# A change to a kernel

A Trainium2 kernel in raw Bass. Each change is traced through the code before it is run; then its result is given, and at the end why.

## The inputs

From the reference program:

~~~python
kernel_name = 'mk_flamingo_gated_d4_seqx_r8_41e615'
~~~

The reference program's inputs, by name, type and shape:

~~~text
x: float32 [4, 256, 256]
ctx_1024: float32 [4, 256, 128]
fside_BxSx2_0: float32 [4, 256, 2]
fside_BxS2xS2_0: float32 [4, 256, 256]
g_xattn: float32 [4]
g_ffn: float32 [4]
L0_xattn_in_proj_w: float32 [256, 128]
L0_xattn_conv_w: float32 [256, 4]
L0_xattn_conv_b: float32 [256]
L0_xattn_x_proj_w: float32 [40, 256]
L0_xattn_dt_proj_w: float32 [256, 8]
L0_xattn_dt_proj_b: float32 [256]
L0_xattn_A_log: float32 [256, 16]
L0_xattn_D: float32 [256]
L0_ffn_A: float32 [8, 64, 256]
L0_ffn_B: float32 [8, 256, 64]
L0_ffn_Wr: float32 [8, 256]
L0_ffn_br: float32 [8]
L1_xattn_Wq: float32 [256, 2048]
L1_xattn_Wk: float32 [128, 2048]
L1_xattn_Wv: float32 [128, 2048]
L1_xattn_Wo: float32 [2048, 256]
L1_xattn_gq: float32 [128]
L1_xattn_gk: float32 [128]
L1_ffn_w_gate: float32 [1024, 256]
L1_ffn_w_up: float32 [1024, 256]
L1_ffn_w_down: float32 [256, 1024]
L2_xattn_Wq: float32 [256, 256]
L2_xattn_Wkv: float32 [128, 512]
L2_xattn_Wout: float32 [256, 256]
L2_xattn_bout: float32 [256]
L2_ffn_gate_w: float32 [8, 256]
L2_ffn_w_up: float32 [8, 1024, 256]
L2_ffn_w_down: float32 [8, 256, 512]
L3_ffn_gate_w: float32 [256, 768]
L3_ffn_up_w: float32 [256, 768]
L3_ffn_down_w: float32 [768, 256]
L3_ffn_gate_scale: float32 [768]
L3_ffn_up_scale: float32 [768]
L3_ffn_down_scale: float32 [256]
~~~

## The kernel

This version passes the check below. Parts that the changes do not touch are left out, as marked.

~~~python
from contextlib import ExitStack
import numpy as np
import concourse.bass as bass
from concourse import mybir
ALU = mybir.AluOpType
ACT = mybir.ActivationFunctionType
AX = mybir.AxisListType
F32 = mybir.dt.float32
BF16 = mybir.dt.bfloat16
F16 = mybir.dt.float16
P = 128
NB, SEQ, DM = 4, 256, 256
NT = NB * SEQ // P
NTOK = NB * SEQ
DC = DM // P
CTX = 128
# ... lines 17 to 25 left out
class Core:
    def __init__(self, nc, ctx, dram):
        self.nc, self.dram = nc, dram
        sb = lambda name, shape, dt=F32: ctx.enter_context(nc.sbuf_tensor(name, shape, dt))
        self.X = sb("X", [P, NT, DM])
# ... lines 31 to 40 left out
        self.bank = ctx.enter_context(nc.psum_tensor("bank", [P, 8, HALF], F32))
# ... lines 42 to 52 left out
class Stage:
    def __init__(self, core, name):
        self.core, self.nc, self.name = core, core.nc, name
# ... lines 56 to 68 left out
    def sb(self, name, shape, dt=F32):
        return self.stack.enter_context(self.nc.sbuf_tensor(f"{self.name}_{name}", shape, dt))
    def sem(self, name):
        self.core.semaphores.append(self.nc.alloc_semaphore(name=f"{self.name}_{name}"))
        return self.core.semaphores[-1]
    def norm_vector(self, dve):
        c = self.core
        halves = [range(h * NT // 2, (h + 1) * NT // 2) for h in range(2)]
        for tiles in halves:
            for t in tiles:
                dve.bn_stats(c.stats[:, t, :], c.X[:, t, :]).then_inc(self.stats_done, 1)
# ... lines 80 to 82 left out
        for h, tiles in enumerate(halves):
# ... lines 84 to 87 left out
            for t in tiles:
                dve.tensor_scalar(c.xn[:, t, :], c.X[:, t, :], c.meanvar[:, t, 0:1], c.rstd[:, t:t + 1],
# ... lines 90 to 113 left out
def stage_setup(core):
    nc, d = core.nc, core.dram
    with core.stage("setup") as s:
# ... lines 117 to 119 left out
        with nc.Block() as block:
            @block.sync
            def _(sp):
                sp.dma_start(core.X[:, :, :], d["x"].rearrange("(t p) d -> p t d", p=P)).then_inc(loaded, 16)
# ... lines 124 to 140 left out
def stage_store(core):
    nc, d = core.nc, core.dram
    with core.stage("store") as s:
        stored = s.sem("stored")
        with nc.Block() as block:
            @block.sync
            def _(sp):
                sp.dma_start(d["out"].rearrange("(t p) d -> p t d", p=P), core.X[:, :, :]).then_inc(stored, 16)
                sp.wait_ge(stored, 16)
def stage_ssm(core):
    nc, d = core.nc, core.dram
    NS, TAPS, DR = 16, 4, 8
    CC = 2
    PAD = TAPS - 1
    with core.stage("ssm") as s:
        w_in, ctxT = s.sb("w_in", [P, CC * P]), s.sb("ctxT", [P, NTOK])
# ... lines 157 to 163 left out
        padded = s.sb("padded", [P, CC, NB, SEQ + PAD])
# ... lines 165 to 171 left out
        decay = s.sb("decay", [P, 2, NB, SEQ])
# ... lines 173 to 179 left out
        names = ("in_done", "pad_ready", "padded_zero", "conv_done", "u_ready", "bc_done", "dt1_done", "dt1_copied",
                 "dt2_done", "pre_ready", "abs_done", "e_ready", "small_known", "delta_ready", "soft", "a_exp",
                 "a_ready", "step", "parts_hi",
                 "parts_ready", "du_ready", "b_done", "b_copied", "c_done", "decay_ready", "drive_ready", "scanned",
                 "seen_ready", "summed", "silu_z_done", "y_ready", "y_turned", "added")
        S = {n: s.sem(n) for n in names}
        bank = core.bank
        gate = core.gates[:, 0:1]
        two = lambda a: a.rearrange("p (h n) -> p h n", h=2)
        with nc.Block() as block:
            @block.sync
            def _(sp):
                for dst, n in ((ctxT, "ctxT"), (w_in, "l0x_in"), (w_dt2, "l0x_dt2")):
# ... lines 193 to 196 left out
            def _(pe):
                pe.wait_ge(w_s, 4 * 16)
                for k in range(CC):
                    for h in range(2):
                        last = pe.matmul(bank[:, 2 * k + h, :], w_in[:, k * P:(k + 1) * P],
                                         ctxT[:, h * HALF:(h + 1) * HALF], start=True, stop=True)
# ... lines 203 to 256 left out
                for t in range(NT):
# ... lines 258 to 261 left out
                    for k in range(CC):
                        last = pe.transpose(bank[:, t % 4, k * P:(k + 1) * P],
                                            seen[:, k, b * SEQ + h * P:b * SEQ + (h + 1) * P], core.ident[:, :])
                    last.then_inc(S["y_turned"], 1)
            @block.scalar
            def _(act):
                act.wait_ge(S["padded_zero"], 1)
                for k in range(CC):
                    act.wait_ge(S["in_done"], k + 1)
                    for h in range(2):
                        last = act.copy(padded[:, k, 2 * h:2 * h + 2, PAD:PAD + SEQ],
# ... lines 273 to 302 left out
                def decays(n):
                    for k in range(CC):
                        await_count(act, S["scanned"], CC * n + (k - 1))
                        act.activation(decay[:, k, :, 1:SEQ], delta[:, k, :].rearrange("p (b n) -> p b n", b=NB)[:, :, 1:SEQ],
# ... lines 307 to 339 left out
            def _(dve):
                steps = [0]
                def chain(ins):
                    steps[0] += 1
                    ins.then_inc(S["step"], 1)
                    dve.wait_ge(S["step"], steps[0])
                dve.wait_ge(w_s, 4 * 16)
                dve.wait_ge(S["padded_zero"], 2)
                for k in range(CC):
                    dve.wait_ge(S["pad_ready"], k + 1)
                    out = conv[:, k, :].rearrange("p (b n) -> p b n", b=NB)
                    tap = lambda j: padded[:, k, :, j:j + SEQ]
# ... lines 352 to 413 left out
                for t in range(NT):
                    dve.wait_ge(S["y_turned"], t + 1)
                    dve.scalar_tensor_tensor(core.X[:, t, :], bank[:, t % 4, 0:DM], gate, core.X[:, t, :],
                                             ALU.mult, ALU.add).then_inc(S["added"], 1)
def one_hot_max(dve, s, chain, e, m, rank8, rank, top, hot):
# ... lines 419 to 421 left out
    chain(dve.tensor_reduce(top, rank, AX.X, ALU.max))
    chain(dve.tensor_tensor(hot, rank, wide(top), ALU.is_equal))
def stage_lora_moe(core):
# ... lines 425 to 428 left out
    with core.stage("lora") as s:
# ... lines 430 to 439 left out
        bank = core.bank
        lgp = bank[:, 4, 0:NT * NE].rearrange("p (t e) -> p t e", e=NE)
        gate = core.gates[:, 4:5]
        with nc.Block() as block:
# ... lines 444 to 502 left out
            def _(dve):
                links = [0]
                def chain(ins):
                    links[0] += 1
                    ins.then_inc(chained, 1)
                    dve.wait_ge(chained, links[0])
# ... lines 509 to 514 left out
                chain(dve.tensor_reduce(m1[:, :], lg[:, :, :], AX.X, ALU.max))
                dve.tensor_tensor(lg[:, :, :], lg[:, :, :], wide(m1[:, :]), ALU.subtract).then_inc(shifted, 1)
                dve.wait_ge(exps, 1)
                dve.tensor_reduce(total[:, :], e8[:, :, :], AX.X, ALU.add)
                chain(dve.tensor_reduce(emax[:, :], e8[:, :, :], AX.X, ALU.max))
# ... lines 520 to 523 left out
                def add(t):
                    dve.wait_ge(out_done, t + 1)
                    dve.scalar_tensor_tensor(core.X[:, t, :], bank[:, 5 + t % 2, 0:DM], gate, core.X[:, t, :],
# ... lines 527 to 538 left out
def stage_attention_16(core):
    nc, d = core.nc, core.dram
    NH, HD = 16, 128
# ... lines 542 to 546 left out
    with core.stage("a16") as s:
        ctxT, ctx_nat = s.sb("ctxT", [P, NTOK]), s.sb("ctx_nat", [P, NT, CTX])
# ... lines 549 to 551 left out
        wo, wq = s.sb("wo", [P, 2, DM]), s.sb("wq", [P, 2, DC, HD])
# ... lines 553 to 557 left out
        prob, total, inverse = s.sb("prob", [P, 2, 2, SEQ]), s.sb("total", [P, 2, 2]), s.sb("inverse", [P, 2, 2])
        p_hi, p_lo = s.sb("p_hi", [P, 2, 2, SEQ], F16), s.sb("p_lo", [P, 2, 2, SEQ], F16)
        mixT = s.sb("mixT", [P, 2, SEQ])
# ... lines 561 to 569 left out
        S = {n: s.sem(n) for n in names}
        bank = core.bank
        gate = core.gates[:, 1:2]
        with nc.Block() as block:
            @block.sync
            def _(sp):
                sp.dma_start(ctxT[:, :], d["ctxT"]).then_inc(in_s, 16)
# ... lines 577 to 582 left out
                def load_q(h, k):
                    sp.dma_start(wq[:, k, :, :], d["l1x_q"][bass.ds(h, 1)].rearrange("h (c p) n -> p (h c) n", p=P)
# ... lines 585 to 600 left out
            def _(pe):
# ... lines 602 to 604 left out
                def keys_of(i, k, m):
# ... lines 606 to 609 left out
                    pe.matmul(bank[:, 2 * k + m, :], wk[:, k, :], ctxT[:, m * HALF:(m + 1) * HALF], start=True, stop=True
# ... lines 611 to 621 left out
                def two_heads(i, first=False):
                    for k in range(2):
                        for m in range(2):
# ... lines 625 to 627 left out
                            elif k == 1:
                                sums_of(i, 0, 1)
                            elif not first:
# ... lines 631 to 640 left out
                def queries(n, i, m, p):
                    pe.wait_ge(wq_in[p], 16 * i + 16)
                    await_count(pe, S["q_logs"], n - 1)
                    for c in range(DC):
                        last = pe.matmul(bank[:, 6 + p, :], wq[:, p, c, :], core.xnT[:, c, m * HALF:(m + 1) * HALF],
# ... lines 646 to 654 left out
                def scores(n, m, p, j):
# ... lines 656 to 658 left out
                    for q in range(2):
                        last = pe.matmul(bank[:, 2 + j, q * SEQ:(q + 1) * SEQ],
                                         query[:, p, (2 * j + q) * P:(2 * j + q + 1) * P],
                                         keys[:, bass.ds(n - NH * m, 1), b * SEQ:(b + 1) * SEQ].rearrange("p h n -> p (h n)"),
                                         start=True, stop=True)
                    last.then_inc(S["s_done"], 1)
                def turn(n, j):
# ... lines 666 to 668 left out
                    for kc in range(2):
                        for q in range(2):
                            last = pe.transpose(bank[:, 4, kc * SEQ + q * P:kc * SEQ + (q + 1) * P],
                                                prob[:, j, q, kc * P:(kc + 1) * P], core.ident[:, :])
                    last.then_inc(S["p_turned"], 1)
                def mix(n, m, j):
# ... lines 675 to 678 left out
                    for c, p, kc in products:
                        last = pe.matmul(bank[:, 5, 0:SEQ], c[:, 2 * (2 * m + j) + kc, :], p[:, j, kc, :],
# ... lines 681 to 731 left out
            def _(act):
# ... lines 733 to 748 left out
                def two_heads(i, first=False):
                    for k in range(2):
                        for m in range(2):
# ... lines 752 to 754 left out
                            elif k == 1:
                                key_factor(i, 0, 1)
                            elif not first:
# ... lines 758 to 780 left out
                def exps(n, p, j):
# ... lines 782 to 786 left out
                    for q in range(2):
                        last = act.activation(prob[:, j, q, :], bank[:, 2 + j, q * SEQ:(q + 1) * SEQ], ACT.Exp,
# ... lines 789 to 791 left out
                def bring_mix(n, j):
# ... lines 793 to 795 left out
                    act.activation(mixT[:, j, :], bank[:, 5, 0:SEQ], ACT.Copy, scale=c_back[:, 0:1]).then_inc(S["mixT_ready"], 1)
# ... lines 797 to 828 left out
            def _(pool):
                pool.memset(ln_scale[:, :], LN_SCALE).then_inc(consts, 1)
                def normalise(n, j):
                    i = 2 * n + j
                    pool.wait_ge(S["inv_ready"], i + 1)
                    pool.tensor_tensor(prob[:, j, :, :], prob[:, j, :, :],
                                       inverse[:, j, :].unsqueeze(2).to_broadcast([P, 2, SEQ]), ALU.mult
                                       ).then_inc(S["p_ready"], 1)
                with pool.Fori(0, 2 * NH) as n:
                    for j in range(2):
                        normalise(n, j)
            @block.vector
            def _(dve):
# ... lines 842 to 855 left out
                dve.tensor_reduce(row_top[:, :], ctx_nat[:, :, :].rearrange("p t n -> p (t n)"), AX.X, ALU.max,
                                  apply_absolute_value=True).then_inc(S["row_topped"], 1)
# ... lines 858 to 875 left out
                def top(n, j):
# ... lines 877 to 879 left out
                    dve.tensor_reduce(bias[:, j, :], bank[:, 2 + j, :].rearrange("p (q n) -> p q n", q=2), AX.X, ALU.max,
# ... lines 881 to 908 left out
                def add(m):
                    dve.wait_ge(S["out_done"], 2 * NH * (m + 1))
                    for j in range(2):
                        for q in range(2):
                            t = 4 * m + 2 * j + q
                            last = dve.scalar_tensor_tensor(core.X[:, t, :], bank[:, j, q * DM:(q + 1) * DM], gate,
                                                            core.X[:, t, :], ALU.mult, ALU.add)
# ... lines 916 to 929 left out
def stage_bitnet(core):
# ... lines 931 to 936 left out
    with core.stage("bit") as s:
# ... lines 938 to 956 left out
        consts, sums, sums_out, tern_ready, step = (s.sem(n) for n in ("consts", "sums", "sums_out", "tern_ready", "step"))
# ... lines 958 to 961 left out
        w_scaled, tern_up = s.sem("w_scaled"), s.sem("tern_up")
# ... lines 963 to 965 left out
        bank = core.bank
        gate = core.gates[:, 5:6]
        half_bf = lambda b: bank[:, b, :].bitcast(BF16)
        with nc.Block() as block:
# ... lines 970 to 1096 left out
            def _(pool):
                pool_steps = [0]
                def chain(ins):
                    pool_steps[0] += 1
                    ins.then_inc(up_step, 1)
                    pool.wait_ge(up_step, pool_steps[0])
# ... lines 1103 to 1107 left out
                pool.wait_ge(w_scaled, 1)
# ... lines 1109 to 1117 left out
            def _(dve):
                steps = [0]
                def chain(ins):
                    steps[0] += 1
                    ins.then_inc(step, 1)
                    dve.wait_ge(step, steps[0])
# ... lines 1124 to 1128 left out
                def sum_sizes(i):
                    dve.wait_ge(loaded[i], 16)
                    dve.tensor_reduce(rowsum[:, i:i + 1], raw[i][:, :], AX.X, ALU.add, apply_absolute_value=True
                                      ).then_inc(sums, 1)
                def scales_of(a, b):
# ... lines 1134 to 1136 left out
                    dve.reciprocal(wback[:, a:b], wscale[:, a:b]).then_inc(w_scaled, 1)
# ... lines 1138 to 1143 left out
                chain(dve.tensor_reduce(amax[:, :], core.xn[:, :, :], AX.X, ALU.max, apply_absolute_value=True))
# ... lines 1145 to 1158 left out
                dve.wait_ge(w_scaled, 2)
                ternary(2)
                def butterflies(t):
# ... lines 1162 to 1173 left out
                    chain(dve.tensor_reduce(amax2[:, col], f0, AX.X, ALU.max, apply_absolute_value=True))
# ... lines 1175 to 1184 left out
                def add(t):
                    dve.wait_ge(out_done, t + 1)
                    dve.scalar_tensor_tensor(core.X[:, t, :], bank[:, 6, 0:DM], back2[:, t:t + 1], core.X[:, t, :],
# ... lines 1188 to 1195 left out
def stage_attention_32(core):
    nc, d = core.nc, core.dram
    NH, HD = 32, 8
    SCALE = float(HD) ** -0.5
    FREQS = (1.0, 0.01)
    PI = 3.1415925
    TURN_HI, TURN_LO = 6.28125, 2 * float(np.pi) - 6.28125
    EXPONENT = 0x7F800000
    TINY = 1e-30
    TOP = 2.0 ** 11
    XN_TOP = float(DM) ** 0.5
    SHIFT = 24
    SHIFT_ONE = 2.0 ** 13
    VW = HD + 1
    QUAD = 4
    ROWS = P // QUAD
    NQ = NH // QUAD
    NSTEP = NB * NQ
    AHEAD = 4
    NBLOCK = NSTEP // 2
    NSH = 4
    with core.stage("a32") as s:
        ctxT, wq, wkv, wout = s.sb("ctxT", [P, NTOK]), s.sb("wq", [P, DC, DM]), s.sb("wkv", [P, 2 * DM]), s.sb("wout", [P, DC, DM])
        bout = s.sb("bout", [P, DM])
        ident16 = s.sb("ident16", [P, P], F16)
        tall = s.sb("tall", [P, 4])
        bound, power, w_scale, exp_scale = s.sb("bound", [P, 2]), s.sb("power", [P, 2]), s.sb("w_scale", [P, 2]), s.sb("exp_scale", [P, 1])
        pos = s.sb("pos", [P, NT, 2])
        angle, turns, trig = (s.sb(n, [P, NT, 2, 4]) for n in ("angle", "turns", "trig"))
        cos8, sin8 = s.sb("cos8", [P, NT, HD]), s.sb("sin8", [P, NT, HD])
        straight, crossed = s.sb("straight", [P, 2, 2 * DM]), s.sb("crossed", [P, 2, 2 * DM])
        roped = s.sb("roped", [P, 2, 2 * DM])
        slots = s.sb("slots", [P, 2, 2, NH, ROWS], F16)
# ... lines 1229 to 1239 stand in the diff
                 "inv_done", "attn_ready", "attn_turned", "attnT_ready", "out_done", "bias_added", "added")
        S = {n: s.sem(n) for n in names}
        placed = [s.sem(f"placed{k}") for k in range(NSH)]
        bank = core.bank
# ... lines 1244 to 1250 stand in the diff
                sp.dma_start(wkv[:, :], d["l2x_kv"]).then_inc(S["w_in"], 16)
                sp.dma_start(ctxT[:, :], d["ctxT"]).then_inc(S["w_in"], 16)
                sp.dma_start(pos[:, :, :], d["pos"].rearrange("(t p) k -> p t k", p=P)).then_inc(S["pos_in"], 16)
                for dst, n in ((wq, "l2x_q"), (wout, "l2x_out")):
                    sp.dma_start(dst[:, :, :], d[n].rearrange("(c p) n -> p c n", p=P)).then_inc(S["w_in"], 16)
                sp.dma_start(bout[:, :], d["l2x_bout"].partition_broadcast(P)).then_inc(S["w_in"], 16)
                for n in range(NBLOCK):
                    b, u = n // (NQ // 2), 2 * (n % (NQ // 2))
                    sp.wait_ge(S["shift_ready"], n + 1)
                    for k in range(2):
                        sp.dma_start(q_stack[SHIFT:P:ROWS, u + k, b * SEQ:(b + 1) * SEQ],
                                     shift[QUAD * k:QUAD * (k + 1), n % NSH, :]).then_inc(placed[n % NSH], 16)
            @block.tensor
            def _(pe):
                s.norm_tensor(pe)
                pe.wait_ge(S["tall_ready"], 1)
                pe.matmul(bank[:, 7, 0:2], core.ones[:, :], bound[:, :], start=True, stop=True).then_inc(S["bounded"], 1)
                pe.wait_ge(s.xnT_ready, 4)
                pe.wait_ge(S["w_scaled"], 2)
                pe.wait_ge(S["ident16_ready"], 1)
                def project(t):
                    if t >= 2:
                        pe.wait_ge(S["crossed_r"], t - 1)
                        pe.wait_ge(S["v_ready"], t - 1)
                    for c in range(DC):
                        pe.matmul(bank[:, t % 2, 0:DM], core.xnT[:, c, t * P:(t + 1) * P], wq[:, c, :],
                                  start=c == 0, stop=c == DC - 1)
                    pe.matmul(bank[:, t % 2, DM:2 * DM], ctxT[:, t * P:(t + 1) * P], wkv[:, 0:DM], start=True, stop=True
                              ).then_inc(S["qk_done"], 1)
                    pe.matmul(bank[:, 2 + t % 2, 0:DM], ctxT[:, t * P:(t + 1) * P], wkv[:, DM:2 * DM], start=True, stop=True
# ... lines 1281 to 1304 left out
                def products(f, i, into):
                    b, u = f // NQ, f % NQ
                    rows = slice(ROWS * i, ROWS * (i + 1))
                    return [(bank[:, into, q * SEQ:(q + 1) * SEQ],
                             q_stack[rows, u, b * SEQ + q * P:b * SEQ + (q + 1) * P],
                             k_stack[rows, u, b * SEQ:(b + 1) * SEQ]) for q in range(2)]
                def find_pair(f, p):
# ... lines 1312 to 1314 left out
                    elif m >= 2:
                        pe.wait_ge(S["top_done"], m - 1)
                    first = 2 * (m % 2) if f < AHEAD else 0
                    heads = [products(f, 2 * p + j, first + j) for j in range(2)]
                    for q in range(2):
                        for j in range(2):
                            last = pe.matmul(heads[j][q][0], heads[j][q][1], heads[j][q][2], start=True, stop=True)
                    last.then_inc(S["found"], 1)
                def turn_tops(n):
                    pe.wait_ge(S["top_done"], 4 * (n + 1))
                    for q in range(2):
                        last = pe.transpose(bank[0:2 * QUAD, turned_bank(n), q * P:(q + 1) * P], tops[:, n % 3, q, :],
                                            core.ident[:, :])
                    last.then_inc(S["top_turned"], 1)
                def scores(f, p):
                    b, u = f // NQ, f % NQ
                    m = 2 * f + p
                    if m >= 2:
                        pe.wait_ge(S["exp_done"], m - 1)
                    for kt in range(2):
                        for j in range(2):
                            rows = slice(ROWS * (2 * p + j), ROWS * (2 * p + j + 1))
                            last = pe.matmul(bank[:, 2 + 2 * p + j, kt * SEQ:(kt + 1) * SEQ],
                                             k_stack[rows, u, b * SEQ + kt * P:b * SEQ + (kt + 1) * P],
                                             q_stack[rows, u, b * SEQ:(b + 1) * SEQ], start=True, stop=True)
                    last.then_inc(S["st_done"], 1)
                def weigh(f):
                    b, u = f // NQ, f % NQ
# ... lines 1343 to 1352 stand in the diff
                    for q in range(2):
                        last = pe.transpose(bank[:, 6 + f % 2, SEQ + q * P:SEQ + (q + 1) * P],
                                            outT[:, f % 2, q * P:(q + 1) * P], core.ident[:, :])
                    last.then_inc(S["quad_turned"], 1)
                for f in range(AHEAD):
                    for p in range(2):
                        find_pair(f, p)
                    if f % 2 == 1:
                        turn_tops(f // 2)
                for f in range(NSTEP):
# ... lines 1363 to 1386 stand in the diff
                def turn_out(t):
                    pe.wait_ge(S["attn_ready"], NQ * (t // 2 + 1))
                    if t >= 2:
                        pe.wait_ge(S["attnT_ready"], t - 1)
                    for c in range(DC):
                        last = pe.transpose(bank[:, t % 2, c * P:(c + 1) * P], attn[:, t, c * P:(c + 1) * P], core.ident[:, :])
                    last.then_inc(S["attn_turned"], 1)
                turn_out(0)
                for t in range(NT):
                    if t + 1 < NT:
                        turn_out(t + 1)
                    pe.wait_ge(S["attnT_ready"], t + 1)
                    if t >= 2:
                        pe.wait_ge(S["added"], t - 1)
                    for c in range(DC):
                        last = pe.matmul(bank[:, 2 + t % 2, 0:DM], attnT[:, t % 2, c, :], wout[:, c, :], start=c == 0, stop=c == DC - 1)
                    last.then_inc(S["out_done"], 1)
            @block.scalar
            def _(act):
                s.norm_scalar(act)
                act.copy(ident16[:, :], core.ident[:, :]).then_inc(S["ident16_ready"], 1)
# ... lines 1408 to 1414 stand in the diff
                def bring_values(t):
                    act.wait_ge(S["values_done"], t + 1)
                    act.copy(values[:, t, :, 0:HD], bank[:, 2 + t % 2, 0:DM].rearrange("p (h d) -> p h d", d=HD)
                             ).then_inc(S["v_ready"], 1)
                def high(t):
                    act.wait_ge(S["roped_ready"], t + 1)
                    if t >= 2:
                        act.wait_ge(S["turned32"], t - 1)
                    for k in range(2):
                        src = roped[:, t % 2, k * DM:(k + 1) * DM].rearrange("p (h d) -> p h d", d=HD)
                        dst = slots[:, t % 2, k, :, 0:3 * HD].rearrange("p h (r d) -> p h r d", d=HD)
                        dst = dst[:, :, 0:2, :] if k else dst[:, :, 0:3:2, :]
                        last = act.copy(dst, src.unsqueeze(2).to_broadcast([P, NH, 2, HD]))
                    last.then_inc(S["hi_ready"], 1)
                def bring_q(t):
                    act.wait_ge(S["turned32"], t + 1)
                    act.copy(q_stack[:, :, t * P:(t + 1) * P], half(4 + 2 * (t % 2)).rearrange("p (u n) -> p u n", u=NQ)
                             ).then_inc(S["q_stacked"], 1)
# ... lines 1433 to 1440 stand in the diff
                    if n >= NSH:
                        act.wait_ge(placed[n % NSH], 32 * (n // NSH))
                    act.activation(shift[:, n % NSH, :], bank[0:2 * QUAD, turned_bank(n), 0:SEQ], ACT.Copy,
# ... lines 1444 to 1452 stand in the diff
                    if f >= 2:
                        act.wait_ge(S["quad_turned"], f - 1)
                    act.copy(outT[:, f % 2, :], bank[:, 6 + f % 2, 0:SEQ]).then_inc(S["outT_ready"], 1)
                negate(0)
                negate(1)
                for f in range(NSTEP):
                    n = f // 2 + 1
                    if f % 2 == 0 and f >= 2 and n < NBLOCK:
# ... lines 1461 to 1468 stand in the diff
                    if t >= 2:
                        act.wait_ge(S["out_done"], t - 1)
                    act.copy(attnT[:, t % 2, :, :], bank[:, t % 2, 0:DM].rearrange("p (c n) -> p c n", c=DC)
                             ).then_inc(S["attnT_ready"], 1)
            @block.gpsimd
            def _(pool):
                pool.memset(slots[:, :, :, :, :].rearrange("p i k h n -> p (i k h n)").bitcast(mybir.dt.uint32), 0
                            ).then_inc(S["slots_clear"], 1)
                pool.wait_ge(S["slots_clear"], 1)
                pool.memset(slots[:, :, 1, :, SHIFT:SHIFT + 1], SHIFT_ONE).then_inc(S["slots_clear"], 1)
                pool.memset(values[:, :, :, HD:VW], 1.0).then_inc(S["values_one"], 1)
                def low(t):
                    pool.wait_ge(S["hi_ready"], t + 1)
                    for k in range(2):
                        src = roped[:, t % 2, k * DM:(k + 1) * DM].rearrange("p (h d) -> p h d", d=HD)
                        at = 2 if k else 1
                        last = pool.tensor_tensor(slots[:, t % 2, k, :, at * HD:(at + 1) * HD], src, slots[:, t % 2, k, :, 0:HD],
                                                  ALU.subtract)
                    last.then_inc(S["lo_ready"], 1)
                for t in range(NT):
                    pool.wait_ge(S["crossed_r"], t + 1)
                    if t >= 2:
                        pool.wait_ge(S["lo_ready"], t - 1)
                        pool.wait_ge(S["hi_ready"], t - 1)
                    pool.tensor_tensor(roped[:, t % 2, :], straight[:, t % 2, :], crossed[:, t % 2, :], ALU.add
                                       ).then_inc(S["roped_ready"], 1)
                    if t >= 1:
                        low(t - 1)
                low(NT - 1)
                pool.wait_ge(S["w_in"], 5 * 16)
                pool.wait_ge(s.xn_ready, NT)
                pool.tensor_scalar(bout[:, :], bout[:, :], gate, None, ALU.mult).then_inc(S["bias_added"], 1)
                pool.wait_ge(S["bias_added"], 1)
                pool.tensor_tensor(core.X[:, :, :], core.X[:, :, :], bout[:, :].unsqueeze(1).to_broadcast([P, NT, DM]), ALU.add
                                   ).then_inc(S["bias_added"], 1)
            @block.vector
            def _(dve):
                steps = [0]
                def chain(ins):
                    steps[0] += 1
                    ins.then_inc(S["step"], 1)
# ... lines 1510 to 1515 stand in the diff
                    ins = dve.tensor_scalar(sines[:, :, :, f], pos[:, :, :], FREQS[f], None, ALU.mult)
                chain(ins)
                chain(dve.tensor_scalar(angle[:, :, 1, :], angle[:, :, 0, :], float(np.pi) / 2, None, ALU.add))
                chain(dve.tensor_scalar(turns[:, :, :, :], angle[:, :, :, :], 0.5 / float(np.pi), ROUND, ALU.mult, ALU.add))
                chain(dve.tensor_scalar(turns[:, :, :, :], turns[:, :, :, :], ROUND, None, ALU.subtract))
# ... lines 1521 to 1534 stand in the diff
                chain(dve.tensor_scalar(bits, bits, EXPONENT, None, ALU.bitwise_and))
                chain(dve.reciprocal(w_scale[:, :], power[:, :]))
                dve.tensor_scalar(w_scale[:, :], w_scale[:, :], TOP, None, ALU.mult).then_inc(S["scaled"], 1)
                dve.tensor_scalar(power[:, :], power[:, :], 1.0 / TOP, None, ALU.mult).then_inc(S["step"], 1)
                steps[0] += 1
                dve.wait_ge(S["trig_done"], 1)
                pairs = lambda a: a.rearrange("p t (k two) -> p t k two", two=2)
                for e in range(2):
                    dve.tensor_copy(pairs(cos8[:, :, :])[:, :, :, e], trig[:, :, 1, :])
                    ins = dve.tensor_scalar(pairs(sin8[:, :, :])[:, :, :, e], trig[:, :, 0, :], (-1.0, 1.0)[e], None, ALU.mult)
                chain(ins)
                dve.scalar_tensor_tensor(exp_scale[:, :], power[:, 0:1], SCALE, power[:, 1:2], ALU.mult, ALU.mult)
                heads = lambda a: a.rearrange("p (h n) -> p h n", n=HD)
                wide = lambda a: a.unsqueeze(1).to_broadcast([P, 2 * NH, a.shape[-1]])
                at = lambda a, e: a.rearrange("p (h n two) -> p h n two", two=2, n=HD // 2)[:, :, :, e]
                def rotate(t):
                    if t >= 2:
                        dve.wait_ge(S["roped_ready"], t - 1)
                    dve.wait_ge(S["qk_done"], t + 1)
                    dve.tensor_tensor(heads(straight[:, t % 2, :]), heads(bank[:, t % 2, :]), wide(cos8[:, t, :]), ALU.mult)
                    for e in range(2):
                        last = dve.tensor_tensor(at(crossed[:, t % 2, :], e), at(bank[:, t % 2, :], 1 - e),
                                                 wide(sin8[:, t, :].rearrange("p (n two) -> p n two", two=2)[:, :, e]), ALU.mult)
                    last.then_inc(S["crossed_r"], 1)
                def bring_k(t):
                    dve.wait_ge(S["turned32"], t + 1)
                    dve.tensor_copy(k_stack[:, :, t * P:(t + 1) * P], half(5 + 2 * (t % 2)).rearrange("p (u n) -> p u n", u=NQ)
# ... lines 1562 to 1564 left out
                    if t >= 2:
                        bring_k(t - 2)
                bring_k(NT - 2)
                bring_k(NT - 1)
                def top_pair(f, p):
                    m = 2 * f + p
                    dve.wait_ge(S["found"], m + 1)
                    if f % 2 == 0 and p == 0 and f // 2 >= 3:
                        dve.wait_ge(S["top_turned"], f // 2 - 2)
                    first, at = QUAD * (f % 2) + 2 * p, 2 * (m % 2) if f < AHEAD else 0
                    dve.tensor_reduce(tops[:, f // 2 % 3, :, first:first + 2].rearrange("p q h -> p h q"),
                                      bank[:, at:at + 2, :].rearrange("p h (q n) -> p h q n", q=2),
                                      AX.X, ALU.max).then_inc(S["top_done"], 1)
                def normalise(f):
                    b, u = f // NQ, f % NQ
                    dve.wait_ge(S["quad_turned"], f + 1)
                    turned = bank[:, 6 + f % 2, SEQ:2 * SEQ].rearrange("p (q h n) -> p q h n", q=2, n=ROWS)
                    dve.reciprocal(inverse[:, f % 2, :, :], turned[:, :, :, HD]).then_inc(S["inv_done"], 1)
                    dve.wait_ge(S["inv_done"], f + 1)
                    dve.tensor_tensor(attn[:, 2 * b:2 * b + 2, u * ROWS:(u + 1) * ROWS].rearrange("p q (h n) -> p q h n", n=HD),
                                      turned[:, :, :, 0:HD],
                                      inverse[:, f % 2, :, :].unsqueeze(3).to_broadcast([P, 2, QUAD, HD]), ALU.mult
                                      ).then_inc(S["attn_ready"], 1)
                for f in range(AHEAD):
                    for p in range(2):
                        top_pair(f, p)
                for f in range(NSTEP):
# ... lines 1592 to 1601 stand in the diff
                for t in range(NT):
                    dve.wait_ge(S["out_done"], t + 1)
                    dve.scalar_tensor_tensor(core.X[:, t, :], bank[:, 2 + t % 2, 0:DM], gate, core.X[:, t, :],
                                             ALU.mult, ALU.add).then_inc(S["added"], 1)
def stage_moe(core):
    nc, d = core.nc, core.dram
    NE, FF = 8, 512
    JC = FF // P
    NTILE = (2 * NTOK + NE * (P - 1)) // P
    NSLOT = NTILE * P
    XBUF, YBUF = 3, 3
    with core.stage("moe") as s:
        wR, rank8 = s.sb("wR", [P, DC, NE]), s.sb("rank8", [P, NE])
        lg, e8, rest, rank, hot, hot2, place = (s.sb(n, [P, NT, NE]) for n in (
            "lg", "e8", "rest", "rank", "hot", "hot2", "place"))
        m1, emax, esec, top, total = (s.sb(n, [P, NT]) for n in ("m1", "emax", "esec", "top", "total"))
        share = s.sb("share", [P, 2, NT])
        chosen = s.sb("chosen", [P, NT, NE], BF16)
        before, ones_h = s.sb("before", [P, P], BF16), s.sb("ones_h", [P, P], BF16)
        tiles, ends, bases = (s.sb(n, [P, NE]) for n in ("tiles", "ends", "bases"))
        ones8 = s.sb("ones8", [P, NE])
        number, past = s.sb("number", [P, NTILE, NE]), s.sb("past", [P, NTILE, NE])
        owner_f, owner = s.sb("owner_f", [P, NTILE]), s.sb("owner", [P, NTILE], mybir.dt.int32)
        slot_f, slot = s.sb("slot_f", [P, 2, NT]), s.sb("slot", [P, 2, NT], mybir.dt.uint32)
        wup, wdn = s.sb("wup", [P, NE, DC * 2 * FF]), s.sb("wdn", [P, NE, JC * DM])
        xs, xT = s.sb("xs", [P, XBUF, DM]), s.sb("xT", [P, 2, DC, P])
        silu, act_f = s.sb("silu", [P, 2, FF]), s.sb("act_f", [P, 2, FF])
# ... lines 1629 to 1641 left out
        bank = core.bank
# ... lines 1643 to 1646 left out
        with nc.Block() as block:
# ... lines 1648 to 1795 left out
            def _(dve):
                links = [0]
                def chain(ins):
                    links[0] += 1
                    ins.then_inc(chained, 1)
                    dve.wait_ge(chained, links[0])
# ... lines 1802 to 1807 left out
                chain(dve.tensor_reduce(m1[:, :], lg[:, :, :], AX.X, ALU.max))
                dve.tensor_tensor(lg[:, :, :], lg[:, :, :], wide(m1[:, :]), ALU.subtract).then_inc(shifted, 1)
                dve.wait_ge(exps, 1)
                chain(dve.tensor_reduce(emax[:, :], e8[:, :, :], AX.X, ALU.max))
                one_hot_max(dve, s, chain, e8[:, :, :], emax[:, :], ranks, rank[:, :, :], top[:, :], hot[:, :, :])
                chain(dve.scalar_tensor_tensor(rest[:, :, :], hot[:, :, :], -2.0, e8[:, :, :], ALU.mult, ALU.add))
                chain(dve.tensor_reduce(esec[:, :], rest[:, :, :], AX.X, ALU.max))
# ... lines 1815 to 1832 left out
                dve.tensor_reduce(slot_f[:, 0, :], hot[:, :, :], AX.X, ALU.add)
                chain(dve.tensor_reduce(slot_f[:, 1, :], hot2[:, :, :], AX.X, ALU.add))
# ... lines 1835 to 1837 left out
                chain(dve.tensor_reduce(owner_f[:, :], past[:, :, :], AX.X, ALU.add))
# ... lines 1839 to 1857 left out
                for k in range(2):
                    for t in range(NT):
# ... lines 1860 to 1863 left out
                        dve.scalar_tensor_tensor(core.X[:, t, :], back[:, t, k, :], share[:, k, t:t + 1], core.X[:, t, :],
                                                 ALU.mult, ALU.add).then_inc(added, 1)
def stage_smooth_quant(core):
# ... lines 1867 to 1869 left out
    with core.stage("sq") as s:
# ... lines 1871 to 1889 left out
        wq = [s.sb(f"wq{r}", [P, NT, wide(r)], BF16) for r in range(2)]
# ... lines 1891 to 1894 left out
        scaled = s.sb("scaled", [P, 2, DM])
        w_in, c_in, step = s.sem("w_in"), s.sem("c_in"), s.sem("step")
        both = lambda n: [s.sem(f"{n}{r}") for r in range(2)]
# ... lines 1898 to 1905 left out
        bank = core.bank
# ... lines 1907 to 1911 left out
        with nc.Block() as block:
            @block.sync
            def _(sp):
                sp.dma_start(w_turn[0][:, :, :], d["l3x_wT"].rearrange("(c p) n -> p c n", p=P)).then_inc(w_in, 16)
                sp.dma_start(w_nat[0][:, :, :], d["l3x_w"].rearrange("(t p) n -> p t n", p=P)).then_inc(w_in, 16)
                sp.dma_start(w_turn[1][:, :, :], d["ctxT"].rearrange("(c p) n -> p c n", p=P)).then_inc(c_in, 16)
                sp.dma_start(w_nat[1][:, :, :], d["ctx"].rearrange("(t p) n -> p t n", p=P)).then_inc(c_in, 16)
            @block.tensor
            def _(pe):
                s.norm_tensor(pe)
                pe.wait_ge(s.xnT_ready, 4)
                def quantised(r):
# ... lines 1924 to 1930 left out
                    for ints, count, turned, dst, banks in ((x_int, 2, x_turned, xq, XB), (w_int, 1, w_turned, wq, WB)):
# ... lines 1932 to 1983 left out
            def _(pool):
                for r in range(2):
                    pool.wait_ge((w_in, c_in)[r], 2 * 16)
# ... lines 1987 to 1993 left out
            def _(dve):
                steps = [0]
                def chain(ins):
                    steps[0] += 1
                    ins.then_inc(step, 1)
                    dve.wait_ge(step, steps[0])
# ... lines 2000 to 2003 left out
                def quantised(r, turned_x):
                    C = CHUNKS[r]
                    chain(dve.tensor_reduce(amax_x[r][:, :], turned_x, AX.X, ALU.max, apply_absolute_value=True))
# ... lines 2007 to 2019 left out
                    for nat, scale, mult in ((x_nat[r], x_scale[r], x_mult[r]), (w_nat[r], w_scale[r], w_mult[r])):
                        if nat is w_nat[r]:
                            dve.wait_ge(w_smoothed[r], 1)
                        chain(dve.tensor_reduce(scale[:, :], nat[:, :, :], AX.X, ALU.max, apply_absolute_value=True))
# ... lines 2024 to 2034 left out
                    dve.tensor_scalar(wq[r][:, :, :], w_nat[r][:, :, :], ROUND, QMAX, ALU.subtract, ALU.min).then_inc(w_int[r], 1)
# ... lines 2036 to 2043 left out
                def weight_tops(r):
                    chain(dve.tensor_reduce(amax_w[r][:, :], w_turn[r][:, :, :].rearrange("p c (b n) -> p (c b) n", b=NB),
                                            AX.X, ALU.max, apply_absolute_value=True))
# ... lines 2047 to 2049 left out
                dve.wait_ge(w_in, 2 * 16)
# ... lines 2051 to 2059 left out
                for t in range(NT):
                    if t >= 2:
                        dve.wait_ge(times, t - 1)
                    rescale(1, t, scaled[:, t % 2, :]).then_inc(used[1], 1)
                    dve.wait_ge(used[1], t + 1)
                    dve.scalar_tensor_tensor(core.X[:, t, :], scaled[:, t % 2, :], gate, core.X[:, t, :],
                                             ALU.mult, ALU.add).then_inc(times, 1)
def stage_fp8_ffn(core):
# ... lines 2068 to 2073 left out
    with core.stage("fp8") as s:
# ... lines 2075 to 2085 left out
        scaled = s.sb("scaled", [P, 2, DM])
        loaded = [s.sem(f"loaded{i}") for i in range(3)]
        scales, halved, step, rounded = s.sem("scales"), s.sem("halved"), s.sem("step"), s.sem("rounded")
# ... lines 2089 to 2093 left out
        bank = core.bank
# ... lines 2095 to 2100 left out
        with nc.Block() as block:
# ... lines 2102 to 2190 left out
            def _(dve):
                steps = [0]
                def chain(ins):
                    steps[0] += 1
                    ins.then_inc(step, 1)
                    dve.wait_ge(step, steps[0])
# ... lines 2197 to 2231 left out
                for t in range(NT):
# ... lines 2233 to 2235 left out
                    dve.tensor_tensor(scaled[:, t % 2, :], bank[:, t // 2, (t % 2) * DM:(t % 2 + 1) * DM], ds[:, :],
                                      ALU.mult).then_inc(times, 1)
                    dve.wait_ge(times, t + 1)
                    dve.scalar_tensor_tensor(core.X[:, t, :], scaled[:, t % 2, :], gate, core.X[:, t, :],
# ... lines 2240 to 2242 left out
        core = Core(nc, ctx, dram)
# ... lines 2244 to 2251 left out
def _layouts(np, i):
    flat = lambda a: a.reshape(-1, a.shape[-1])
    T = lambda a: a.T
    return {
        "x": flat(i["x"]),
        "ctx": flat(i["ctx_1024"]),
        "ctxT": T(flat(i["ctx_1024"])),
# ... lines 2259 to 2295 left out
def _constants(np):
# ... lines 2297 to 2304 left out
    return {"row_of_ones": np.ones(32 * SEQ, bf16), "row_of_zeros": np.zeros(32 * SEQ, bf16),
# ... lines 2306 to 2308 left out
def kernel(**inputs):
# ... lines 2310 to 2323 left out
    return r.results[0]["out_0_dram"].reshape(NB, SEQ, DM)
~~~

## The check

Each version is built for the chip and then run in the instruction-level simulator with its race detector on. The run must end, and the outputs must be finite and agree with the reference within bounds. A version can fail by a data race, a semaphore race, a deadlock, NaN or inf, wrong values, a read of memory that it has not written, or a refusal by the build. The simulator fills memory that was never written with NaN and refuses most reads of bytes that still belong to an earlier tile. The race detector takes semaphore waits and drains, with what follows from them, as order. Queue order serves between TensorE's matmuls and transposes, except in the row-tile case below; on another engine it does not order a compute instruction's write after an earlier compute instruction's read, whatever the distance. It also counts as data races, when nothing orders them, two engines on one PSUM bank and 32-partition quadrant, reads included; two matmuls from different row tiles of one tiling mode into one bank and quadrant; and two Pool instructions in which different Q7 cores both read or both write the same 16 partitions, the cores being counted from each operand's start partition. A wait on an engine's compute instruction covers its earlier compute instructions. Most reads of SBUF or PSUM bytes last written under another tensor's name are refused, padding included.

## Change 1, to the kernel above

~~~diff
--- before.py
+++ after.py
@@ -1229,11 +1229,11 @@
         values = s.sb("values", [P, NT, NH, VW])
         q_stack, k_stack = s.sb("q_stack", [P, NQ, NTOK], F16), s.sb("k_stack", [P, NQ, NTOK], F16)
         tops, shift = s.sb("tops", [P, 3, 2, 2 * QUAD]), s.sb("shift", [2 * QUAD, NSH, SEQ], F16)
-        prob = s.sb("prob", [P, 4, 4, SEQ])
+        prob = s.sb("prob", [P, 6, 4, SEQ])
         outT = s.sb("outT", [P, 2, SEQ])
         inverse, attn = s.sb("inverse", [P, 2, 2, QUAD]), s.sb("attn", [P, NT, DM])
         attnT = s.sb("attnT", [P, 2, DC, P])
-        names = ("w_in", "pos_in", "step", "trig_done", "tall_ready", "bounded", "scaled", "w_scaled", "ident16_ready",
+        names = ("w_in", "pos_in", "step", "angles_ready", "trig_done", "tall_ready", "bounded", "scaled", "w_scaled", "ident16_ready",
                  "slots_clear", "values_one", "banks_clear", "qk_done", "values_done", "crossed_r", "roped_ready",
                  "hi_ready", "lo_ready", "v_ready", "turned32", "q_stacked", "k_stacked", "found", "top_done",
                  "top_turned", "shift_ready", "st_done", "exp_done", "av_done", "outT_ready", "quad_turned",
@@ -1244,7 +1244,7 @@
         half = lambda j: bank[:, j, :].bitcast(F16)
         gate = core.gates[:, 2:3]
         def turned_bank(n):
-            return 6 if n == 0 else 7
+            return 7 if n == 1 else 6
         with nc.Block() as block:
             @block.sync
             def _(sp):
@@ -1343,10 +1343,12 @@
                     pe.wait_ge(S["exp_done"], 2 * f + 2)
                     if f >= 2:
                         pe.wait_ge(S["attn_ready"], f - 1)
+                    if f % 2 == 0 and f // 2 + 2 < NBLOCK:
+                        pe.wait_ge(S["shift_ready"], f // 2 + 3)
                     for kt in range(2):
                         for i in range(QUAD):
                             last = pe.matmul(bank[ROWS * i:ROWS * i + VW, 6 + f % 2, 0:SEQ], values[:, 2 * b + kt, QUAD * u + i, :],
-                                             prob[:, 2 * (f % 2) + i // 2, 2 * (i % 2) + kt, :], start=kt == 0, stop=kt == 1)
+                                             prob[:, 2 * (f % 3) + i // 2, 2 * (i % 2) + kt, :], start=kt == 0, stop=kt == 1)
                     last.then_inc(S["av_done"], 1)
                 def turn_quad(f):
                     pe.wait_ge(S["outT_ready"], f + 1)
@@ -1363,24 +1365,22 @@
                     n = f // 2 + 1
                     if f % 2 == 0:
                         if f >= 2 and n < NBLOCK:
-                            if f >= 3:
-                                pe.wait_ge(S["attn_ready"], f - 2)
+                            if f >= 4:
+                                pe.wait_ge(S["attn_ready"], f - 3)
                             turn_tops(n)
                         pe.wait_ge(placed[f // 2 % NSH], 32 * (f // 2 // NSH + 1))
                     scores(f, 0)
                     if f + AHEAD < NSTEP:
                         find_pair(f + AHEAD, 0)
+                    if f >= 3:
+                        turn_quad(f - 3)
                     if f >= 2:
-                        turn_quad(f - 2)
-                    if f >= 1:
-                        if f % 2 == 0 and n < NBLOCK:
-                            pe.wait_ge(S["shift_ready"], n + 1)
-                        elif f == 1:
-                            pe.wait_ge(S["shift_ready"], 1)
-                        weigh(f - 1)
+                        weigh(f - 2)
                     scores(f, 1)
                     if f + AHEAD < NSTEP:
                         find_pair(f + AHEAD, 1)
+                turn_quad(NSTEP - 3)
+                weigh(NSTEP - 2)
                 turn_quad(NSTEP - 2)
                 weigh(NSTEP - 1)
                 turn_quad(NSTEP - 1)
@@ -1408,7 +1408,7 @@
                 act.wait_ge(S["scaled"], 1)
                 act.activation(wkv[:, 0:DM], wkv[:, 0:DM], ACT.Copy, scale=w_scale[:, 1:2]).then_inc(S["w_scaled"], 1)
                 act.activation(wq[:, :, :], wq[:, :, :], ACT.Copy, scale=w_scale[:, 0:1]).then_inc(S["w_scaled"], 1)
-                act.wait_ge(S["step"], 7)
+                act.wait_ge(S["angles_ready"], 1)
                 act.activation(trig[:, :, :, :], angle[:, :, :, :], ACT.Sin).then_inc(S["trig_done"], 1)
                 act.wait_ge(S["slots_clear"], 2)
                 act.wait_ge(S["values_one"], 1)
@@ -1433,8 +1433,9 @@
                 for t in range(NT):
                     bring_values(t)
                     high(t)
-                    if t >= 1:
-                        bring_q(t - 1)
+                    if t >= 2:
+                        bring_q(t - 2)
+                bring_q(NT - 2)
                 bring_q(NT - 1)
                 def negate(n):
                     act.wait_ge(S["top_turned"], n + 1)
@@ -1444,9 +1445,9 @@
                                    scale=-1.0 / SHIFT_ONE).then_inc(S["shift_ready"], 1)
                 def exps(f, p):
                     act.wait_ge(S["st_done"], 2 * f + p + 1)
-                    if f >= 2:
-                        act.wait_ge(S["av_done"], f - 1)
-                    act.activation(prob[:, 2 * (f % 2) + p, :, :], bank[:, 2 + 2 * p:4 + 2 * p, :].rearrange(
+                    if f >= 3:
+                        act.wait_ge(S["av_done"], f - 2)
+                    act.activation(prob[:, 2 * (f % 3) + p, :, :], bank[:, 2 + 2 * p:4 + 2 * p, :].rearrange(
                         "p j (t n) -> p (j t) n", t=2), ACT.Exp, scale=exp_scale[:, 0:1]).then_inc(S["exp_done"], 1)
                 def bring_quad(f):
                     act.wait_ge(S["av_done"], f + 1)
@@ -1461,8 +1462,9 @@
                         negate(n)
                     exps(f, 0)
                     exps(f, 1)
-                    if f >= 1:
-                        bring_quad(f - 1)
+                    if f >= 2:
+                        bring_quad(f - 2)
+                bring_quad(NSTEP - 2)
                 bring_quad(NSTEP - 1)
                 for t in range(NT):
                     act.wait_ge(S["attn_turned"], t + 1)
@@ -1510,6 +1512,13 @@
                     dve.wait_ge(S["step"], steps[0])
                 dve.memset(bank[:, 6:8, 0:SEQ], 0.0).then_inc(S["banks_clear"], 1)
                 s.norm_vector(dve)
+                dve.wait_ge(S["w_in"], 5 * 16)
+                dve.tensor_reduce(tall[:, 0:2], wq[:, :, :], AX.X, ALU.max, apply_absolute_value=True)
+                dve.tensor_reduce(tall[:, 2:3], wkv[:, 0:DM], AX.X, ALU.max, apply_absolute_value=True)
+                chain(dve.tensor_reduce(tall[:, 3:4], ctxT[:, :], AX.X, ALU.max, apply_absolute_value=True))
+                chain(dve.tensor_tensor(bound[:, 0:1], tall[:, 0:1], tall[:, 1:2], ALU.add))
+                dve.tensor_scalar(bound[:, 0:1], bound[:, 0:1], XN_TOP, None, ALU.mult)
+                dve.tensor_tensor(bound[:, 1:2], tall[:, 2:3], tall[:, 3:4], ALU.mult).then_inc(S["tall_ready"], 1)
                 dve.wait_ge(S["pos_in"], 16)
                 sines = angle[:, :, 0, :].rearrange("p t (k f) -> p t k f", f=2)
                 for f in range(2):
@@ -1521,14 +1530,7 @@
                 for c in (TURN_HI, TURN_LO):
                     chain(dve.scalar_tensor_tensor(angle[:, :, :, :], turns[:, :, :, :], -c, angle[:, :, :, :],
                                                    ALU.mult, ALU.add))
-                chain(dve.tensor_scalar(angle[:, :, :, :], angle[:, :, :, :], PI, -PI, ALU.min, ALU.max))
-                dve.wait_ge(S["w_in"], 5 * 16)
-                dve.tensor_reduce(tall[:, 0:2], wq[:, :, :], AX.X, ALU.max, apply_absolute_value=True)
-                dve.tensor_reduce(tall[:, 2:3], wkv[:, 0:DM], AX.X, ALU.max, apply_absolute_value=True)
-                chain(dve.tensor_reduce(tall[:, 3:4], ctxT[:, :], AX.X, ALU.max, apply_absolute_value=True))
-                chain(dve.tensor_tensor(bound[:, 0:1], tall[:, 0:1], tall[:, 1:2], ALU.add))
-                dve.tensor_scalar(bound[:, 0:1], bound[:, 0:1], XN_TOP, None, ALU.mult)
-                dve.tensor_tensor(bound[:, 1:2], tall[:, 2:3], tall[:, 3:4], ALU.mult).then_inc(S["tall_ready"], 1)
+                dve.tensor_scalar(angle[:, :, :, :], angle[:, :, :, :], PI, -PI, ALU.min, ALU.max).then_inc(S["angles_ready"], 1)
                 dve.wait_ge(S["bounded"], 1)
                 chain(dve.tensor_scalar(power[:, :], bank[:, 7, 0:2], TINY, None, ALU.max))
                 bits = power[:, :].bitcast(mybir.dt.uint32)
@@ -1592,10 +1594,11 @@
                     ahead = f + AHEAD < NSTEP
                     if ahead:
                         top_pair(f + AHEAD, 0)
-                    if f >= 2:
-                        normalise(f - 2)
+                    if f >= 3:
+                        normalise(f - 3)
                     if ahead:
                         top_pair(f + AHEAD, 1)
+                normalise(NSTEP - 3)
                 normalise(NSTEP - 2)
                 normalise(NSTEP - 1)
                 dve.wait_ge(S["bias_added"], 2)
~~~

### Trace

1. Hunks in order.
 - `prob` grows from 4 to 6 slot pairs, and `angles_ready` is a new name.
 - `turned_bank` gives bank 7 only for n=1, else bank 6.
 - `weigh` gains a `shift_ready` wait, and its `prob` index becomes `f % 3`.
 - The PE main loop runs `turn_quad(f-3)`, then `weigh(f-2)`. The guard of `turn_tops` is `attn_ready` f-3, and the tail is longer.
 - ACT waits for `angles_ready` in place of `step` 7.
 - ACT runs `bring_q(t-2)`, `exps` waits `av_done` f-2, and `bring_quad(f-2)` moves later.
 - DVE computes `tall` and `bound` before the angles; the clamp increments `angles_ready`.
 - DVE runs `normalise(f-3)`.

2. Space. `prob` goes from 16384 to 24576 bytes per partition. The printed tensors of this stage come to about 112 KiB with it: the stacks 32 KiB, `values` 9 KiB, `slots` 8 KiB, `straight`, `crossed` and `roped` 12 KiB, `attn` 8 KiB. Core's sizes are partly left out; its printed SBUF tensor, `X`, is 8 KiB. Nothing printed comes near the roughly 208 KiB that the Trainium skill on SBUF gives as usable.

3. Does a `prob` slot get overwritten early? `exps(3,p)` writes slot 0+p and waits `av_done` 1, so `weigh(0)` has finished. `exps(31,p)` writes slot pair 1 (31%3=1) and waits 29, hence `weigh(28)`, with 28%3=1. `weigh` reads `2 * (f % 3) + i // 2`, the same pair, after `exp_done` 2f+2. The distance is exact.

4. Bank 6 at `turn_tops`. NSTEP=32, NBLOCK=16.
 - f=2, n=2: it writes bank 6 with no `attn_ready` wait. The previous content is `turn_tops(0)`, read by `negate(0)`. PE waited `placed[0]` 32 at f=0, and those DMAs were issued after `shift_ready` 1. Ordered.
 - f=4, n=3: bank 6 was used by `weigh(0)`, `bring_quad(0)`, `turn_quad(0)` and `normalise(0)`. The wait `attn_ready` 1 covers `normalise(0)`, and through `quad_turned` and `outT_ready` the ACT read too.
 - f=28, n=15: the wait for 25 covers `normalise(24)`, the last even one before it. `weigh(26)` comes later in that step.

5. Can `weigh` overwrite tops that are not yet negated? `weigh(0)` at f=2 waits `shift_ready` 3, which is `negate(2)`. `weigh(26)` waits 16, the last. `weigh(28)` has 14+2<16 false, and no later transposed tops exist. Bank 7 held n=1: `weigh(1)` comes at f=3, after `placed[1]` was awaited at f=2, and that follows `shift_ready` 2. Both banks are guarded.

6. `weigh` against the readers of its own bank. `weigh(g)` for g≥2 waits `attn_ready` g-1, which is `normalise(g-2)` on the same bank. `turn_quad(g)` waits `outT_ready` g+1, so the ACT read of columns 0:SEQ is over before PE writes columns SEQ:2*SEQ. Between `weigh(g)` and `turn_quad(g)` PE issues scores, finds and, for even g, no `turn_tops`: the next one is two steps later. Odd g sits in bank 7, where only n=1 was turned. No two engines meet on one bank and quadrant.
 The accumulation bits: `start` at kt=0 clears each quadrant in turn, the four outputs lie in four quadrants, and nothing else with start enters between kt=0 and kt=1.

7. Do the queues cycle? Trip F=10.
 - PE `turn_tops(6)` needs `top_done` 28, the pair of frame 13, which DVE reads at step 9. It needs `attn_ready` 7, `normalise(6)`, also at DVE step 9 and fed by `turn_quad(6)` at PE step 9.
 - `scores(10,0)` needs `exps(9,0)`. `turn_quad(7)` needs `bring_quad(7)`, at ACT step 9 after `exps(9,1)`, which needs only `scores(9,1)` and `weigh(6)`.
 - `weigh(8)` needs `shift_ready` 7. ACT reaches `negate(6)` at the head of step 10, after `bring_quad(7)`, which needs `weigh(7)` from PE step 9.
 - ACT `bring_quad(8)` comes after `exps(10,1)`; PE runs `weigh(8)` then `scores(10,1)` without needing it.
 All edges go backward.

8. The tail. PE: `turn_quad(29)`, `weigh(30)`, `turn_quad(30)`, `weigh(31)`, `turn_quad(31)`. `weigh(30)` needs `attn_ready` 29, `normalise(28)` at DVE step 31. `weigh(31)` needs 30, `normalise(29)`, fed by `turn_quad(29)`. ACT `bring_quad(30)` needs `quad_turned` 29, already given. DVE totals 32 normalisations, so the `turn_out` waits of 8 to 32 are met. Banks 0 to 3 are free: `weigh(31)` awaited `exp_done` 64, and `attn_ready` 30 follows every `top_pair`.

9. `outT` reuse: `bring_quad(g)` waits `quad_turned` g-1, which is `turn_quad(g-2)`. `inverse` is rewritten by DVE itself at distance two, after its own `attn_ready` writes; PE's `turn_quad(g)` was awaited, and PE issued it after `weigh(g)` waited `attn_ready` g-1, so `normalise(g-2)` is ordered.

10. The DVE block move. `w_in` counts five DMAs, 80, and that wait moves with the reduces. `tall` is chained before use, and `bound[:, 0:1]` is chained before its in-place scale. `tall_ready` sits on the last instruction and covers the scale. ACT rewrites `wq` and `wkv` only after `scaled`. The bounded matmul in bank 7 keeps its order: the moved block still follows `norm_vector` and the memset, and the removed predecessors never waited for ACT.

11. `angles_ready`: the clamp reads `angle` after the TURN_LO chain wait and increments on completion. ACT waits 1 before Sin. DVE never touches `angle` again. `steps` stays consistent, since the clamp adds nothing to it. The clamp precedes the `bounded` wait, so ACT cannot starve.

12. `bring_q(t-2)`. Is a projection cycle formed? `bring_q(t-2)` needs turned32 t-1, and `high(t)` in front of it already waits for that value. PE's turn of tile t needs `high(t)` through `low(t)` anyway, so an added wait for `bring_q(t-2)` is satisfiable. All eight calls remain: 0 to 5 in the loop, then 6 and 7.
 A race is another question. Formerly `hi_ready` of tile t came after `bring_q(t-2)` on ACT, so `lo_ready` alone would free bank 4+2*(t%2). Now it does not; a `q_stacked` wait in PE's turn can. Those lines, 1281 to 1304, are left out. The semaphore `q_stacked` exists, and DVE's `bring_k(t-2)` after its rotate already requires the matching `k_stacked` wait there. No fault is shown.

13. Forecast. No printed line gives a certain or possible failure. The riskiest printed access is `turn_tops` into bank 6, closed by `attn_ready` f-3 before it and `shift_ready` f//2+3 after it. The residual risk is the unseen `q_stacked` wait, which would give a race on bank 4 or 6. A pass is expected.

Verdict before the run: it passes the check (chance of passing: 79 in 100).

### Result

The version passed the check. It also gave the right result on a Trainium2 chip.

## Why change 1 passed

A near version failed with a data race:

~~~text
PsumBankConflict: PSUM bank conflict (core 0): Activation READ(bank) and the earlier PE WRITE(bank) both use PSUM bank 6, partitions 0-31, and nothing orders them: the earlier instruction is PE instruction #2056 and engine Activation is only synchronized with PE instructions through #2043.
Prior Instruction I-4307 :  PE Matmult out=[dt.float32@bank_set+3072:[[4096, 9], [1, 256]]] in=[dt.float32@a32_prob_set+256:[[6144, 128], [1, 256]], dt.float32@a32_values_set+288:[[2304, 128], [1, 9]]] start_tensor_calc=False stop_tensor_calc=True tile_size=(128, 32) tile_position=(0, 0) 
[cut]
~~~

From that version to this one:

~~~diff
--- before.py
+++ after.py
@@ -1344,7 +1344,5 @@
                     if f >= 2:
                         pe.wait_ge(S["attn_ready"], f - 1)
-                    if f < 2:
-                        pe.wait_ge(S["shift_ready"], 2)
-                    elif f % 2 == 0 and f // 2 + 2 < NBLOCK:
+                    if f % 2 == 0 and f // 2 + 2 < NBLOCK:
                         pe.wait_ge(S["shift_ready"], f // 2 + 3)
                     for kt in range(2):
~~~

The tightest place is bank 6 in PE trip `f = 2`. `turned_bank(2)` is now 6, so `turn_tops(2)` writes that bank, ACT's `negate(2)` must read it, and `weigh(0)` overwrites it later in the same trip. `if f % 2 == 0 and f // 2 + 2 < NBLOCK` makes `weigh(0)` wait for `shift_ready` 3, which is `negate(2)`. The same test guards `weigh(2)` up to `weigh(26)`, which waits for 16.

The near version sent frame 0 into `if f < 2` and waited only for 2, one short. Its message fits. `bank_set+3072` is bank 6, while `a32_values_set+288` (tile 1, head 0) and `a32_prob_set+256` give f=0, i=0, kt=1, so the PE write is `weigh(0)`. The ACT instruction is not named. It is likely `negate(2)`, since `bring_quad(0)` waits for `av_done`.

The deciding rule comes from the check and the PSUM page: two engines may not use one bank and quadrant at once, reads included. The kernel before change 1 put n=2 in bank 7 and waited for `shift_ready` n + 1 before `weigh(f - 1)`.

The other new distances also hold: `exps` waits for `av_done` f-2 against `f % 3`, and `turn_tops` waits for `attn_ready` f-3.

The trace in hindsight. The forecast was right. Step 5 decided it, with `weigh(0)` waiting for `shift_ready` 3 and `weigh(26)` for 16; the near run confirms that this wait is needed. Step 4 supplied the other direction, from `weigh` to the next `turn_tops`.

Step 1 is false in "from 4 to 6 slot pairs": the dimension goes from 4 to 6 slots, two per frame, hence from 2 to 3 pairs.

Step 12 rested on the left-out PE turn code. Its `q_stacked` wait was not seen, and the `k_stacked` wait was presumed. The clean result settles in the simulator that no race arises there. The chip run gave the right result.

To carry over. When a transposed tile moves to a PSUM bank that a delayed accumulation also uses, compute for the first frames too which completed read each semaphore count stands for, and check that it covers the last reader before the overwrite.
